# Four-layer transformer: cross attention and mixture-of-experts feed-forward over 1024 tokens

A Trainium2 kernel in raw Bass, and a series of changes to it. Each change is traced through the code, then its result is given.

The kernel keeps the 1024 tokens in `G.X` as eight tiles of 128 rows and runs four layers on them, each an attention block and a feed-forward block. Attention first folds the projection weights with the context into `S` and `PV`, or forms roped scores in `SC`, and then `attend` takes a softmax with its maximum subtracted. The feed-forward blocks stream expert weights through slots in SBUF and accumulate all experts in one PSUM tensor, `o_ps`. The tensor engine does matmuls and transposes, the vector and scalar engines evacuate and combine, the gpsimd engine raises to a power, and the sync queue loads weights. Each hand-over between engines is a semaphore: in many blocks a producer starts with a credit, `done(k)` is the count after item `k` with a credit of 2, and `recycle` clears the semaphores between barriers before layers 2 and 3.

## The inputs

The reference program's inputs, by name, type and shape:

~~~text
x: float32 [4, 256, 256]
ctx_512: float32 [4, 64, 64]
L0_xattn_Wq: float32 [256, 256]
L0_xattn_Wkv_expand: float32 [512, 64]
L0_xattn_Wout: float32 [256, 256]
L0_ffn_wg: float32 [256, 8]
L0_ffn_W: float32 [8, 256, 256]
L0_ffn_b: float32 [8, 256]
L1_xattn_Wq: float32 [2048, 256]
L1_xattn_w_kc_q: float32 [16, 128, 192]
L1_xattn_w_kc_kv: float32 [16, 128, 64]
L1_xattn_W_qr: float32 [16, 192, 64]
L1_xattn_W_kr: float32 [16, 64, 64]
L1_xattn_Wo: float32 [256, 2048]
L1_ffn_w_gate_up: float32 [2048, 256]
L1_ffn_w_proj: float32 [256, 1024]
L2_xattn_Wq: float32 [2048, 256]
L2_xattn_w_kc_q: float32 [16, 128, 192]
L2_xattn_w_kc_kv: float32 [16, 128, 64]
L2_xattn_W_qr: float32 [16, 192, 64]
L2_xattn_W_kr: float32 [16, 64, 64]
L2_xattn_Wo: float32 [256, 2048]
L2_ffn_router_w: float32 [8, 256]
L2_ffn_gate_up_proj: float32 [8, 256, 1024]
L2_ffn_down_proj: float32 [8, 512, 256]
L2_ffn_shared_gate_w: float32 [256, 512]
L2_ffn_shared_up_w: float32 [256, 512]
L2_ffn_shared_down_w: float32 [512, 256]
L3_xattn_Wq: float32 [2048, 256]
L3_xattn_w_kc_q: float32 [16, 128, 192]
L3_xattn_w_kc_kv: float32 [16, 128, 64]
L3_xattn_W_qr: float32 [16, 192, 64]
L3_xattn_W_kr: float32 [16, 64, 64]
L3_xattn_Wo: float32 [256, 2048]
L3_ffn_gate_w: float32 [64, 256]
L3_ffn_gate_bias: float32 [64]
L3_ffn_w_up_shared: float32 [256, 512]
L3_ffn_w_down_shared: float32 [512, 256]
L3_ffn_w1_experts: float32 [64, 256, 128]
L3_ffn_w2_experts: float32 [64, 128, 256]
~~~

## The kernel

This version passes the check below. Parts that the changes do not touch are left out, as marked.

~~~python
from contextlib import ExitStack
import numpy as np
import concourse.bass as bass
from concourse import mybir
ALU = mybir.AluOpType
ACT = mybir.ActivationFunctionType
F32 = mybir.dt.float32
BF16 = mybir.dt.bfloat16
AX_X = mybir.AxisListType.X
P = 128
NB, SEQ, D = 4, 256, 256
TOK = NB * SEQ
NT = TOK // P
KC = D // P
NH, HL = 16, 64
HP = NH // 2
DC = 64
BANK = 512
EPS = 1e-5
BIG = 3.0e38
MARK = -3.3e38
STAGES = 8
def done(k):
    return k + 3
CREDIT = 2
class Chain:
    def __init__(self, eng, sem=None):
        self.eng = eng
    def __call__(self, ins):
        self.eng.drain()
    def step(self, n, per):
        pass
class Semaphores:
    def __init__(self, nc):
        self.nc, self.ctx, self.used = nc, ExitStack(), []
    def new(self, name):
        self.used.append(self.ctx.enter_context(self.nc.semaphore(name)))
        return self.used[-1]
    def recycle(self):
        self.nc.all_engine_barrier()
        for s in self.used:
            self.nc.sync.sem_clear(s)
        self.nc.all_engine_barrier()
        self.ctx.close()
        self.used = []
class Mem:
    sems = None
    def __init__(self, nc, tag):
        self.nc, self.tag, self.ctx = nc, tag, ExitStack()
    def __enter__(self):
        return self
    def __exit__(self, *a):
        return self.ctx.__exit__(*a)
    def sb(self, name, shape, dt=F32):
        return self.ctx.enter_context(self.nc.sbuf_tensor(f"{self.tag}_{name}", shape, dt))
    def ps(self, name, shape, dt=F32):
        return self.ctx.enter_context(self.nc.psum_tensor(f"{self.tag}_{name}", shape, dt))
    def sem(self, name):
        return self.sems.new(f"{self.tag}_{name}")
def pairs(eng, n, body):
    if n > 2:
        with eng.Fori(0, n // 2 - 1) as i:
            for p in range(2):
                body(i * 2 + p, p, i, False)
    for p in range(2):
        body(n - 2 + p, p, n // 2 - 1, p == 1 or None)
def norm_stats(nc, link, x, small):
    link(nc.vector.bn_stats(small[:, 0:6], x))
    return nc.vector.bn_aggr(small[:, 6:8], small[:, 0:6])
def inverse_std(nc, link, small, power):
    link(nc.gpsimd.tensor_tensor(small[:, 8:9], small[:, 7:8], power[:, 1:2], ALU.add))
    return nc.gpsimd.tensor_tensor(small[:, 8:9], small[:, 8:9], power[:, 0:1], ALU.pow)
def normalise(nc, x, xn, small):
    return nc.vector.tensor_scalar(xn, x, small[:, 6:7], small[:, 8:9], ALU.subtract, ALU.mult)
def prepare_context(nc, m, a, G):
    with Mem(nc, "ctx") as t:
# ... lines 77 to 83 left out
        with nc.Block() as block:
            @block.sync
            def _(sp):
                sp.dma_start(G.ident[:], a["c_ident"]).then_inc(loaded, 16)
                sp.dma_start(ctx2[:], a["ctx_512"].rearrange("(c p) d -> p c d", p=P)).then_inc(loaded, 16)
                sp.dma_start(rope[:], a["c_rope_k"].rearrange("c p d -> p c d")).then_inc(loaded, 16)
                for n in range(NT):
                    sp.dma_start(G.X[:, n, :], a["x"].rearrange("(n p) d -> p n d", p=P)[:, n, :]).then_inc(loaded, 16)
            @block.vector
            def _(dve):
                link = Chain(dve, chain)
                dve.wait_ge(loaded, 16 * (3 + NT))
                h = DC // 2
                cos = rope[:, 0:1, :].to_broadcast([P, 2, DC])
                sin = rope[:, 1:2, :].to_broadcast([P, 2, DC])
                nc.vector.tensor_copy(half[:, :, 0:h], ctx2[:, :, h:DC])
                link(nc.vector.tensor_copy(half[:, :, h:DC], ctx2[:, :, 0:h]))
                link(nc.vector.memset(G.kbd[:], 0.0))
                link(nc.vector.memset(G.power[:, 0:1], -0.5))
                link(nc.vector.memset(G.power[:, 1:2], EPS))
                link(nc.vector.tensor_tensor(half[:], half[:], sin, ALU.mult))
                link(nc.vector.tensor_tensor(dup[:, :, 0, :], ctx2[:], cos, ALU.mult))
                link(nc.vector.tensor_tensor(dup[:, :, 0, :], dup[:, :, 0, :], half[:], ALU.add))
                nc.vector.tensor_copy(dup[:, :, 1, :], dup[:, :, 0, :]).then_inc(rows_ready, 1)
                dve.wait_ge(turned, 1)
                nc.vector.tensor_copy(G.ctxT[0:DC].rearrange("p (c x) -> p c x", c=2), ps0[0:DC])
# ... lines 110 to 115 left out
            def _(pe):
                pe.wait_ge(rows_ready, 1)
                for c in range(2):
                    nc.tensor.transpose(ps0[0:DC, c, :], ctx2[:, c, :], G.ident[:])
                for c in range(2):
                    mm = nc.tensor.transpose(ps[:, c, :], dup[:, c].rearrange("p a d -> p (a d)"), G.ident[:])
                mm.then_inc(turned, 1)
def fold_layer0(nc, t, a, G, S, PV):
    with Mem(nc, "fold0") as u:
# ... lines 125 to 133 left out
        with nc.Block() as block:
            @block.sync
            def _(sp):
                sp.dma_start(wkv[:], a["L0_wkvT"]).then_inc(loaded, 16)
                sp.dma_start(wq[:], a["L0_xattn_Wq"].rearrange("(c p) i -> p c i", p=P)).then_inc(loaded, 16)
                sp.dma_start(wout[:], a["L0_woutT"].rearrange("(c p) i -> p c i", p=P)).then_inc(loaded, 16)
                sp.dma_start(mask[:], a["c_head_mask"]).then_inc(loaded, 16)
            @block.tensor
            def _(pe):
                pe.wait_ge(loaded, 64)
                for c in range(4):
                    nc.tensor.matmul(ps[:, c, 0:NB * HL], wkv[:, c * P:(c + 1) * P], G.ctxT[0:DC, :],
                                     start=True, stop=True).then_inc(made, 1)
                n = 0
                for oc in range(2):
                    pe.wait_ge(spread, oc + 1)
                    for ic in range(2):
                        for b in range(NB):
                            if n >= 4:
                                pe.wait_ge(saved, n - 3)
                            nc.tensor.matmul(ps2[:, n % 4, :], wq[:, oc, ic * P:(ic + 1) * P],
                                             bd[:, oc, b].rearrange("p h l -> p (h l)"),
                                             start=True, stop=True).then_inc(mul, 1)
                            n += 1
                for oc in range(2):
                    pe.wait_ge(spread, 3 + oc)
                    for b in range(NB):
                        for q in range(2):
# ... lines 162 to 169 left out
            def _(dve):
                dve.wait_ge(loaded, 64)
                for c in range(4):
                    dve.wait_ge(made, c + 1)
                    nc.vector.tensor_scalar(kvT[:, c, :], ps[:, c, 0:NB * HL], 0.25 if c < 2 else 1.0, None,
                                            ALU.mult).then_inc(kept, 1)
                    dve.wait_ge(kept, c + 1)
                    m3 = mask[:].unsqueeze(2).to_broadcast([P, 8, HL])
                    for b in range(NB):
                        k3 = kvT[:, c, b * HL:(b + 1) * HL].unsqueeze(1).to_broadcast([P, 8, HL])
                        ins = nc.vector.tensor_tensor(bd[:, c, b], k3, m3, ALU.mult)
                    ins.then_inc(spread, 1)
# ... lines 182 to 193 left out
                        for q in range(2):
                            act.wait_ge(mul, n + 1)
                            nc.scalar.copy(PV[:, b, 4 * oc + 2 * q:4 * oc + 2 * q + 2, :],
                                           ps2[:, n % 4, :].rearrange("p (r o) -> p r o", r=2)).then_inc(saved, 1)
                            n += 1
                act.wait_ge(saved, n)
def fold_latent(nc, L, a, G, S, PV):
    C = [0, 512, 768, 896, 1024, 1536]
    with Mem(nc, f"fold{L}") as u:
        wa = u.sb("wa", [P, 2, C[-1]])
        wb = u.sb("wb", [DC, 2, 512])
        krT = u.sb("krT", [P, NB * HL])
        Gw = u.sb("Gw", [P, P])
        MT = u.sb("MT", [P, D])
# ... lines 208 to 217 left out
        with nc.Block() as block:
            @block.sync
            def _(sp):
                with sp.Fori(0, HP // 2) as i:
                    for p in range(2):
                        j = i * 2 + p
                        sp.wait_ge(s_made, done(j - 2))
                        sp.dma_start(wa[:, p, :], a[f"L{L}_wa"][bass.ds(j, 1)].rearrange("j p c -> p (j c)")).then_inc(loaded[p], 16)
                        sp.dma_start(wb[:, p, :], a[f"L{L}_wb"][bass.ds(j, 1)].rearrange("j p c -> p (j c)")).then_inc(loaded[p], 16)
            @block.tensor
            def _(pe):
                for s in (kr_g, n_made, m_made, pv_made, s_made):
                    pe.sem_inc(s, CREDIT)
                with pe.Fori(0, HP // 2) as i:
                    for p in range(2):
# ... lines 233 to 262 left out
                        mm.then_inc(pv_made, 1)
                        pe.wait_ge(m_kept, done(j))
                        pe.wait_ge(s0_kept, done(j - 1))
                        pe.wait_ge(s1_kept, done(j - 1))
                        for ic in range(KC):
                            for h in range(2):
                                mm = nc.tensor.matmul(d_ps[:, h, ic * 256:(ic + 1) * 256], MT[64 * h:64 * h + 64, ic * P:(ic + 1) * P],
                                                      krT[64 * h:64 * h + 64, :], start=True, stop=True)
                        mm.then_inc(s_made, 1)
            def keep_scores(copy, j, h):
                src = d_ps[:, h, :].rearrange("p (c l) -> p c l", l=HL)
                dst = S[:, :, :, bass.ds(j * 2 + h, 1), :].rearrange("p c b h l -> p (c b) (h l)")
                return copy(dst, src)
            @block.scalar
            def _(act):
                for s in (kr_g_kept, m_kept, s0_kept):
                    act.sem_inc(s, CREDIT)
                with act.Fori(0, HP // 2) as i:
                    for p in range(2):
                        j = i * 2 + p
                        act.wait_ge(kr_g, done(j))
                        act.wait_ge(s_made, done(j - 1))
                        nc.scalar.copy(krT[:], ab_ps[:, 0:256])
                        nc.scalar.copy(Gw[:], ab_ps[:, 256:384]).then_inc(kr_g_kept, 1)
                        act.wait_ge(m_made, done(j))
                        nc.scalar.copy(MT[:], c_ps[:, 0:D]).then_inc(m_kept, 1)
                        act.wait_ge(s_made, done(j))
                        keep_scores(nc.scalar.copy, j, 0).then_inc(s0_kept, 1)
            @block.vector
            def _(dve):
                for s in (n_kept, pv_kept, s1_kept):
                    dve.sem_inc(s, CREDIT)
                with dve.Fori(0, HP // 2) as i:
                    for p in range(2):
# ... lines 297 to 301 left out
                        nc.vector.tensor_copy(PV[:, :, bass.ds(j, 1), :].rearrange("p b j o -> p (b j) o"),
                                              f_ps[:].rearrange("p c (b o) -> p (c b) o", b=2)).then_inc(pv_kept, 1)
                        dve.wait_ge(s_made, done(j))
                        keep_scores(nc.vector.tensor_copy, j, 1).then_inc(s1_kept, 1)
def attend(nc, L, G, S, PV, SC=None, causal=None):
    X = G.X
    with Mem(nc, f"att{L}") as u:
        xn = u.sb("xn", [P, 2, D])
        xT = u.sb("xT", [P, 2, D])
        E = u.sb("E", [P, 2, NH, HL])
# ... lines 312 to 323 left out
        with nc.Block() as block:
            @block.tensor
            def _(pe):
# ... lines 327 to 334 left out
                def score(t, p, b):
                    pe.wait_ge(xT_ready, done(t))
                    pe.wait_ge(shifted, done(t - 2))
                    for half in range(2):
                        for c in range(KC):
                            rhs = S[:, c, b, 8 * half:8 * half + 8, :].rearrange("p q h l -> p (q h l)")
                            mm = nc.tensor.matmul(s_ps[:, p, half * BANK:(half + 1) * BANK], xT[:, p, c * P:(c + 1) * P],
                                                  rhs, start=c == 0, stop=c == KC - 1)
                    mm.then_inc(scored, 1)
                if ahead:
                    turn_x(0, 0)
                    turn_x(1, 1)
                    score(0, 0, bass.ds(0, 1))
                def tile(t, p, i, last):
                    if ahead and last is not True:
                        score(t + 1, 1 - p, bass.ds(i + p, 1))
# ... lines 351 to 365 left out
            def _(dve):
# ... lines 367 to 387 left out
                def tile(t, p, i, last):
                    sm.step(t, 4)
                    if ahead:
                        dve.wait_ge(scored, done(t))
                        s = s_ps[:, p, :].rearrange("p (h l) -> p h l", h=NH)
                    else:
# ... lines 394 to 400 left out
                    nc.vector.tensor_tensor(E[:, p], s, mx[:, p, :].unsqueeze(2).to_broadcast([P, NH, HL]),
                                            ALU.subtract).then_inc(shifted, 1)
                    if ahead and last is False:
                        stats(t + 2, p)
# ... lines 405 to 409 left out
                    nc.vector.tensor_tensor(E[:, p], E[:, p], mx[:, p, :].unsqueeze(2).to_broadcast([P, NH, HL]),
                                            ALU.mult).then_inc(probs, 1)
                    add(t)
                pairs(dve, NT, tile)
                dve.wait_ge(added, done(NT - 1))
            @block.gpsimd
            def _(pool):
                if ahead:
                    link = Chain(pool, pool_chain)
                    pool.sem_inc(inv_ready, CREDIT)
                    def invert(t, p, i, last):
                        link.step(t, 1)
                        pool.wait_ge(stats_ready, done(t))
                        inverse_std(nc, link, small[:, p, :], G.power).then_inc(inv_ready, 1)
                    pairs(pool, NT, invert)
            @block.scalar
            def _(act):
                for s in (xT_ready, exped, pT_ready):
                    act.sem_inc(s, CREDIT)
                def keep_x(t, p):
                    act.wait_ge(turned, done(t))
                    act.wait_ge(scored, done(t - 2))
                    nc.scalar.copy(xT[:, p, :], x_ps[:, 0:D]).then_inc(xT_ready, 1)
                if ahead:
                    keep_x(0, 0)
                    keep_x(1, 1)
                def tile(t, p, i, last):
                    act.wait_ge(shifted, done(t))
                    nc.scalar.activation(E[:, p], E[:, p], ACT.Exp).then_inc(exped, 1)
                    act.wait_ge(p_turned, done(t))
                    act.wait_ge(attended, done(t - 2))
                    nc.scalar.copy(pT[:, p], p_ps[:]).then_inc(pT_ready, 1)
                    if ahead and last is False:
                        keep_x(t + 2, p)
                pairs(act, NT, tile)
def roped_scores(nc, a, G, XT, SC, PV):
    C = [0, 512, 1024, 1152, 1664, 2048]
    with Mem(nc, "fold1") as u:
# ... lines 448 to 453 left out
        M = u.sb("M", [P, 2, KC, 2, P])
# ... lines 455 to 465 left out
        with nc.Block() as block:
            @block.sync
            def _(sp):
                sp.dma_start(tab[:], a["c_rope_q"]).then_inc(tab_loaded, 16)
                with sp.Fori(0, HP // 2) as i:
                    for p in range(2):
                        j = i * 2 + p
                        sp.wait_ge(scored, j * 4 + 5)
                        sp.dma_start(wa[:, p, :], a["L1_wa"][bass.ds(j, 1)].rearrange("j p c -> p (j c)")).then_inc(loaded[p], 16)
                        sp.dma_start(wb[:, p, :], a["L1_wb"][bass.ds(j, 1)].rearrange("j p c -> p (j c)")).then_inc(loaded[p], 16)
            @block.tensor
            def _(pe):
                pe.sem_inc(pv_made, 4)
                pe.sem_inc(scored, 9)
# ... lines 480 to 482 left out
                with pe.Fori(0, HP // 2) as i:
                    for p in range(2):
# ... lines 485 to 496 left out
                        for r in range(2):
# ... lines 498 to 522 left out
                            for half in range(2):
                                pe.wait_ge(roped, done(h * 4 + 2 * half + 1))
                                for t in range(4 * half, 4 * half + 4):
                                    b = t // 2
                                    for s in range(3):
                                        mm = nc.tensor.matmul(s_ps[:, t, :], y[:, s, t * P:(t + 1) * P], W2[:, r, s, b * HL:(b + 1) * HL],
                                                              start=s == 0, stop=s == 2)
                                mm.then_inc(scored, 1)
            @block.scalar
            def _(act):
                for s in (kn_kept, m_kept, w_kept, sc_kept, pv_kept):
                    act.sem_inc(s, CREDIT)
                with act.Fori(0, HP // 2) as i:
                    for p in range(2):
# ... lines 537 to 540 left out
                        nc.scalar.copy(krT[:], kn_ps[:, 0:256])
                        nc.scalar.copy(Nw[:], kn_ps[:, 256:512]).then_inc(kn_kept, 1)
                        for r in range(2):
                            h = j * 2 + r
                            act.wait_ge(m_made, done(h))
                            act.wait_ge(qb_made, h * 4 + 4)
                            nc.scalar.copy(M[:, r].rearrange("p i q x -> p i (q x)"), m_ps[:]).then_inc(m_kept, 1)
                            act.wait_ge(w_made, done(h))
                            act.wait_ge(scored, h * 2 + 7)
                            nc.scalar.copy(W2[:, r], w_ps[:, 0:3]).then_inc(w_kept, 1)
                            act.wait_ge(pv_made, j * 2 + r + 5)
                            nc.scalar.copy(PV[:, 2 * r:2 * r + 2, bass.ds(j, 1), :].rearrange("p b j o -> p (b j) o"), f_ps[:]).then_inc(pv_kept, 1)
                            act.wait_ge(scored, h * 2 + 11)
                            nc.scalar.copy(SC[:, :, bass.ds(h, 1), :].rearrange("p t h l -> p (t h) l"), s_ps[:]).then_inc(sc_kept, 1)
            @block.vector
            def _(dve):
                dve.sem_inc(roped, CREDIT)
                dve.wait_ge(tab_loaded, 16)
                with dve.Fori(0, HP // 2) as i:
                    for p in range(2):
                        for r in range(2):
                            h = i * 4 + p * 2 + r
                            for n in range(4):
# ... lines 564 to 566 left out
                                if qc == 0:
                                    dve.wait_ge(scored, h * 2 + 8 + half)
                                for s in ((0, 1) if qc == 0 else (2,)):
                                    v = q_ps[:, qc, :].rearrange("p (b t) -> p b t", b=2)
# ... lines 571 to 573 left out
def quantise(nc, a, gu_dst, down_dst):
    CH = 12
    with Mem(nc, "quant") as u:
        w = u.sb("w", [P, CH, BANK])
        ones = u.sb("ones", [P, P], BF16)
        wb = u.sb("wb", [P, 2, BANK], BF16)
        ab = u.sb("ab", [P, 2, BANK], BF16)
        sc = u.sb("sc", [P, BANK], BF16)
        yb = u.sb("yb", [P, BANK], BF16)
        edge = u.sb("edge", [P, BANK])
        tb = u.sb("tb", [P, BANK], BF16)
        res = u.sb("res", [P, 2, BANK], BF16)
        ps = u.ps("ps", [P, 2, BANK])
        loaded, ready, summed, quantised, widened, stored = (u.sem(n) for n in ("loaded", "ready", "summed", "quantised", "widened", "stored"))
        with nc.Block() as block:
            @block.sync
            def _(sp):
                sp.dma_start(w[:, 0:8].rearrange("p (e c) x -> p e c x", e=2), a["L1_gu"].rearrange("e c p k g f -> p e c (k g f)")).then_inc(loaded, 16)
                sp.dma_start(w[:, 8:12].rearrange("p c x -> p (c x)").rearrange("p (e c x) -> p e c x", e=2, c=4),
                             a["L1_down"].rearrange("e c p o -> p e c o")).then_inc(loaded, 16)
                sp.wait_ge(widened, CH)
                sp.dma_start(gu_dst.rearrange("e c p k g f -> p e c (k g f)"), w[:, 0:8].rearrange("p (e c) x -> p e c x", e=2)).then_inc(stored, 16)
                sp.dma_start(down_dst.rearrange("e c p o -> p e c o"),
                             w[:, 8:12].rearrange("p c x -> p (c x)").rearrange("p (e c x) -> p e c x", e=2, c=4)).then_inc(stored, 16)
                sp.wait_ge(stored, 32)
            @block.tensor
            def _(pe):
                for n in range(CH):
                    pe.wait_ge(ready, n + 1)
                    nc.tensor.matmul(ps[:, n % 2, :], ones[:], ab[:, n % 2, :], start=True, stop=True).then_inc(summed, 1)
            @block.vector
            def _(dve):
                link = Chain(dve)
                nc.vector.memset(ones[:], 0.0)
                dve.drain()
                nc.vector.memset(ones[0:64, 0:64], 1.0)
                nc.vector.memset(ones[64:P, 64:P], 1.0)
                def start(n):
                    link(nc.vector.tensor_copy(wb[:, n % 2, :], w[:, n, :]))
                    nc.vector.scalar_tensor_tensor(out=ab[:, n % 2, :], in0=wb[:, n % 2, :], scalar=-1.0, in1=wb[:, n % 2, :],
                                                   op0=ALU.mult, op1=ALU.max).then_inc(ready, 1)
                dve.wait_ge(loaded, 32)
                start(0)
                for n in range(CH):
                    if n + 1 < CH:
                        start(n + 1)
                    dve.wait_ge(summed, n + 1)
                    if n >= 2:
                        dve.wait_ge(widened, n - 1)
                    b = wb[:, n % 2, :]
                    link(nc.vector.tensor_scalar(sc[:], ps[:, n % 2, :], 1.0 / 64, 1e-8, ALU.mult, ALU.max))
                    link(nc.vector.tensor_scalar(edge[:], sc[:], 257.0 / 512, None, ALU.mult))
                    nc.vector.tensor_tensor(tb[:], b, edge[:], ALU.is_gt)
                    link(nc.vector.scalar_tensor_tensor(out=yb[:], in0=b, scalar=-1.0, in1=edge[:], op0=ALU.mult, op1=ALU.is_gt))
                    link(nc.vector.tensor_tensor(tb[:], yb[:], tb[:], ALU.subtract))
                    link(nc.vector.tensor_tensor(yb[:], tb[:], sc[:], ALU.mult))
                    link(nc.vector.tensor_tensor(yb[:], yb[:], b, ALU.add))
                    link(nc.vector.tensor_tensor(res[:, n % 2, :], b, yb[:], ALU.subtract))
                    nc.vector.memset(tb[:, 0:1], 0.0).then_inc(quantised, 1)
            @block.scalar
            def _(act):
                for n in range(CH):
                    act.wait_ge(quantised, n + 1)
                    nc.scalar.copy(w[:, n, :], res[:, n % 2, :]).then_inc(widened, 1)
def rms_scale(nc, G, squares, inv):
    H1 = 1024
    with Mem(nc, "rms") as u:
# ... lines 641 to 644 left out
        with nc.Block() as block:
            @block.vector
            def _(dve):
                nc.vector.memset(ones[:], 1.0).then_inc(ready, 1)
                dve.wait_ge(summed, 1)
                nc.vector.tensor_scalar(inv[:], ps[:], 1.0 / H1, float(np.finfo(np.float32).eps), ALU.mult, ALU.add).then_inc(scaled, 1)
            @block.tensor
            def _(pe):
                pe.wait_ge(ready, 1)
                for t in range(NT):
                    mm = nc.tensor.matmul(ps[:, t:t + 1], squares[:, t * P:(t + 1) * P], ones[:], start=True, stop=True)
                mm.then_inc(summed, 1)
            @block.gpsimd
            def _(pool):
                pool.wait_ge(scaled, 1)
                nc.gpsimd.tensor_tensor(inv[:], inv[:], G.power[:, 0:1].to_broadcast([P, NT]), ALU.pow).then_inc(raised, 1)
                pool.wait_ge(raised, 1)
def normalise_all(nc, tag, G, XT):
    with Mem(nc, tag) as u:
        small = u.sb("small", [P, NT, 9])
# ... lines 665 to 667 left out
        with nc.Block() as block:
            @block.vector
            def _(dve):
                for t in range(NT):
                    nc.vector.bn_stats(small[:, t, 0:6], G.X[:, t, :])
                dve.drain()
                for t in range(NT):
                    ins = nc.vector.bn_aggr(small[:, t, 6:8], small[:, t, 0:6])
                ins.then_inc(stats_ready, 1)
                dve.wait_ge(inv_ready, 1)
                for t in range(NT):
                    normalise(nc, G.X[:, t, :], xn[:, t, :], small[:, t, :]).then_inc(normed, 1)
            @block.gpsimd
            def _(pool):
                pool.wait_ge(stats_ready, 1)
                inv = small[:, :, 8]
                nc.gpsimd.tensor_tensor(inv, small[:, :, 7], G.power[:, 1:2].to_broadcast([P, NT]), ALU.add)
                pool.drain()
                nc.gpsimd.tensor_tensor(inv, inv, G.power[:, 0:1].to_broadcast([P, NT]), ALU.pow).then_inc(inv_ready, 1)
            @block.tensor
            def _(pe):
                for t in range(NT):
                    pe.wait_ge(normed, t + 1)
                    for c in range(KC):
                        mm = nc.tensor.transpose(ps[:, t, c * P:(c + 1) * P], xn[:, t, c * P:(c + 1) * P], G.ident[:])
                    mm.then_inc(turned, 1)
            @block.scalar
            def _(act):
                for t in range(NT):
                    act.wait_ge(turned, t + 1)
                    nc.scalar.copy(XT[:, :, t * P:(t + 1) * P], ps[:, t, 0:D].rearrange("p (c x) -> p c x", c=KC)).then_inc(kept, 1)
                act.wait_ge(kept, NT)
def route(nc, tag, G, XT, w_dram, rows, E, extra, kind, bias_dram=None):
    GR, GS = 8, E // 8
# ... lines 702 to 735 left out
            def _(sp):
                sp.dma_start(w[:], w_dram.rearrange("(c p) e -> p c e", p=P)).then_inc(loaded, 16)
                if bias_dram is not None:
                    sp.dma_start(bias[:], bias_dram.partition_broadcast(P)).then_inc(loaded, 16)
                sp.wait_ge(kept, 2)
                sp.dma_start(rows[0:E + extra, :], rt[:]).then_inc(stored, 16)
                sp.wait_ge(stored, 16)
            @block.tensor
            def _(pe):
                pe.wait_ge(loaded, 16 if bias_dram is None else 32)
                for t in range(NT):
                    for c in range(KC):
                        mm = nc.tensor.matmul(ps[:, t, :], XT[:, c, t * P:(t + 1) * P], w[:, c, :], start=c == 0, stop=c == KC - 1)
                mm.then_inc(logits, 1)
                pe.wait_ge(combined, 1)
                for t in range(NT):
                    mm = nc.tensor.transpose(rps[:, t * P:(t + 1) * P], sel[:, t, :], G.ident[:])
                mm.then_inc(turned, 1)
            @block.scalar
            def _(act):
                act.wait_ge(shifted, 1)
                nc.scalar.activation(val[:], val[:], ACT.Exp).then_inc(exped, 1)
# ... lines 758 to 813 left out
            def _(act):
                for h in range(2):
                    for c in range(KC):
                        nc.scalar.copy(ot[:, c, h * BANK:(h + 1) * BANK], o_ps[:, c, h * BANK:(h + 1) * BANK]).then_inc(kept, 1)
            @block.tensor
            def _(pe):
                for t in range(NT):
                    pe.wait_ge(kept, 2 if t < NT // 2 else 4)
                    if t >= 4:
                        pe.wait_ge(added, t - 3)
                    for c in range(KC):
                        mm = nc.tensor.transpose(t_ps[:, t % 4, c * P:(c + 1) * P], ot[:, c, t * P:(t + 1) * P], G.ident[:])
                    mm.then_inc(turned, 1)
            @block.vector
            def _(dve):
                for t in range(NT):
                    dve.wait_ge(turned, t + 1)
                    y = t_ps[:, t % 4, 0:D]
                    if scale_of is None:
                        nc.vector.tensor_tensor(G.X[:, t, :], G.X[:, t, :], y, ALU.add).then_inc(added, 1)
                    else:
                        nc.vector.scalar_tensor_tensor(out=G.X[:, t, :], in0=y, scalar=scale_of[:, t:t + 1], in1=G.X[:, t, :],
                                                       op0=ALU.mult, op1=ALU.add).then_inc(added, 1)
                dve.wait_ge(added, NT)
def linear_experts(nc, a, G, XT, rows, o_ps):
    E = 8
# ... lines 840 to 849 left out
            def _(sp):
                sp.dma_start(b_sb[:], a["L0_ffn_b"]).then_inc(first, 16)
                sp.dma_start(comb[:], rows[0:E, :]).then_inc(first, 16)
                with sp.Fori(0, E // 2) as i:
                    for p in range(2):
                        e = i * 2 + p
                        sp.wait_ge(used, done(e - 2))
                        sp.dma_start(w[:, p], a["L0_w"][bass.ds(e, 1)].rearrange("e p c o -> p (e c) o")).then_inc(loaded[p], 16)
                        sp.dma_start(cb[:, p], rows[bass.ds(e, 1), :].partition_broadcast(P).rearrange("p e t -> p (e t)")).then_inc(loaded[p], 16)
            @block.vector
            def _(dve):
                dve.sem_inc(scaled, CREDIT)
                with dve.Fori(0, E // 2) as i:
                    for p in range(2):
                        e = i * 2 + p
                        dve.wait_ge(loaded[p], (i + 1) * 32)
                        dve.wait_ge(used, done(e - 2))
                        for c in range(KC):
                            ins = nc.vector.tensor_tensor(xs[:, p, c, :], XT[:, c, :], cb[:, p, :], ALU.mult)
                        ins.then_inc(scaled, 1)
# ... lines 870 to 877 left out
                def expert(e, p, i, last):
                    pe.wait_ge(loaded[p], (i + 1) * 32)
                    pe.wait_ge(scaled, done(e))
                    for h in range(2):
                        for oc in range(KC):
                            for c in range(KC):
                                mm = nc.tensor.matmul(o_ps[:, oc, h * BANK:(h + 1) * BANK], w[:, p, c, oc * P:(oc + 1) * P],
                                                      xs[:, p, c, h * BANK:(h + 1) * BANK], start=False,
                                                      stop=last is True and c == KC - 1, skip_group_check=True)
                    mm.then_inc(used, 1)
                pairs(pe, E, expert)
                pe.wait_ge(used, done(E - 1))
def glu_experts(nc, L, E, G, XT, gu_dram, down_dram, rows, o_ps, squares=None):
    FC = 4
    with Mem(nc, f"glu{L}") as u:
# ... lines 893 to 906 left out
        with nc.Block() as block:
            @block.sync
            def _(sp):
                with sp.Fori(0, E) as e:
                    if rows is not None:
                        sp.wait_ge(scaled, e * 2 + 1)
                        sp.dma_start(cb[:, 0, :], rows[bass.ds(e, 1), :].partition_broadcast(P).rearrange("p e t -> p (e t)")).then_inc(cb_loaded, 16)
                    for c in range(FC):
                        sp.wait_ge(folded, e * 8 - 8 + 4 + c + 1 + 8)
                        sp.dma_start(wg[:, c], gu_dram[bass.ds(e, 1), c].rearrange("e p k g f -> p (e k) g f")).then_inc(loaded[c], 16)
                        sp.dma_start(wd[:, c], down_dram[bass.ds(e, 1), c].rearrange("e p o -> p (e o)")).then_inc(loaded[c], 16)
            @block.tensor
            def _(pe):
# ... lines 920 to 926 left out
                def make(e, q):
# ... lines 928 to 937 left out
                    mm.then_inc(hidden, 1)
                def fold(e, q, last):
                    s, h, c = e * 8 + q, q // FC, q % FC
                    pe.wait_ge(gated, done(s))
                    for oc in range(KC):
                        mm = nc.tensor.matmul(o_ps[:, oc, h * BANK:(h + 1) * BANK], wd[:, c, oc * P:(oc + 1) * P], hid[:, q % 2, :],
                                              start=False, stop=last and c == FC - 1, skip_group_check=True)
                    mm.then_inc(folded, 1)
                def expert(e, last):
                    for q in range(8):
                        if q < 7:
                            make(e, q + 1)
                        elif not last:
                            make(e + 1, 0)
                        fold(e, q, last)
# ... lines 953 to 955 left out
                expert(E - 1, True)
                pe.wait_ge(folded, 8 * E + 8)
            @block.scalar
            def _(act):
# ... lines 960 to 972 left out
            def _(dve):
# ... lines 974 to 979 left out
                def scale(e, h):
# ... lines 981 to 985 left out
                    ins.then_inc(scaled, 1)
                def expert(e, last):
                    for q in range(8):
                        s, h = e * 8 + q, q // FC
                        dve.wait_ge(silued, done(s))
                        dve.wait_ge(folded, s + 7)
                        nc.vector.tensor_tensor(hid[:, q % 2, :], sg[:, q % 2, :], g_ps[:, q % 2, 1, :], ALU.mult).then_inc(gated, 1)
                        if squares is not None:
                            dve.wait_ge(squared, done(s))
# ... lines 995 to 1002 left out
                if rows is not None:
                    scale(0, 0)
                with dve.Fori(0, E - 1) as e:
                    expert(e, False)
                expert(E - 1, True)
def relu2_experts(nc, E, G, XT, w1_dram, w2_dram, rows, o_ps):
    with Mem(nc, "moe") as u:
        w1 = u.sb("w1", [P, 2, KC, P])
        w2 = u.sb("w2", [P, 2, D])
        cb = u.sb("cb", [P, 2, TOK])
        r = u.sb("r", [P, 2, TOK])
        v = u.sb("v", [P, 2, TOK])
        zero = u.sb("zero", [P, BANK])
        h_ps = u.ps("h_ps", [P, 2, TOK])
        zeroed, hidden, relued, weighted, acted, folded = (u.sem(n) for n in ("zeroed", "hidden", "relued", "weighted", "acted", "folded"))
        loaded = [u.sem("loaded0"), u.sem("loaded1")]
        with nc.Block() as block:
            @block.sync
            def _(sp):
                with sp.Fori(0, E // 2) as i:
                    for p in range(2):
                        e = i * 2 + p
                        sp.wait_ge(folded, done(e - 2))
                        sp.dma_start(w1[:, p], w1_dram[bass.ds(e, 1)].rearrange("e p c f -> p (e c) f")).then_inc(loaded[p], 16)
                        sp.dma_start(w2[:, p], w2_dram[bass.ds(e, 1)].rearrange("e p o -> p (e o)")).then_inc(loaded[p], 16)
                        sp.dma_start(cb[:, p], rows[bass.ds(e, 1), :].partition_broadcast(P).rearrange("p e t -> p (e t)")).then_inc(loaded[p], 16)
            @block.tensor
            def _(pe):
                pe.sem_inc(hidden, CREDIT)
                pe.sem_inc(folded, CREDIT)
                pe.wait_ge(zeroed, 1)
                for oc in range(KC):
                    for h in range(2):
                        nc.tensor.matmul(o_ps[:, oc, h * BANK:(h + 1) * BANK], zero[:, 0:P], zero[:],
                                         start=True, stop=False, skip_group_check=True)
                def make(e, p, n):
                    pe.wait_ge(loaded[p], n)
                    pe.wait_ge(relued, done(e - 2))
                    for k in range(KC):
                        for h in range(2):
                            mm = nc.tensor.matmul(h_ps[:, p, h * BANK:(h + 1) * BANK], w1[:, p, k, :], XT[:, k, h * BANK:(h + 1) * BANK],
                                                  start=k == 0, stop=k == KC - 1)
                    mm.then_inc(hidden, 1)
                def expert(e, p, i, last):
                    if last is not True:
                        make(e + 1, 1 - p, (i + 1 + p) * 48)
                    pe.wait_ge(acted, done(e))
                    for oc in range(KC):
                        for h in range(2):
                            mm = nc.tensor.matmul(o_ps[:, oc, h * BANK:(h + 1) * BANK], w2[:, p, oc * P:(oc + 1) * P],
                                                  r[:, p, h * BANK:(h + 1) * BANK], start=False, stop=last is True, skip_group_check=True)
                    mm.then_inc(folded, 1)
                make(0, 0, 48)
                pairs(pe, E, expert)
                pe.wait_ge(folded, done(E - 1))
            @block.scalar
            def _(act):
                act.sem_inc(relued, CREDIT)
                with act.Fori(0, E // 2) as i:
                    for p in range(2):
                        e = i * 2 + p
                        act.wait_ge(hidden, done(e))
                        act.wait_ge(folded, done(e - 2))
                        nc.scalar.activation(r[:, p, :], h_ps[:, p, :], ACT.Relu).then_inc(relued, 1)
            @block.vector
            def _(dve):
                nc.vector.memset(zero[:], 0.0).then_inc(zeroed, 1)
                dve.sem_inc(weighted, CREDIT)
                dve.sem_inc(acted, CREDIT)
                with dve.Fori(0, E // 2) as i:
                    for p in range(2):
                        e = i * 2 + p
                        dve.wait_ge(loaded[p], (i + 1) * 48)
                        dve.wait_ge(relued, done(e))
                        nc.vector.tensor_tensor(v[:, p, :], r[:, p, :], cb[:, p, :], ALU.mult).then_inc(weighted, 1)
                        dve.wait_ge(weighted, done(e))
                        nc.vector.tensor_tensor(r[:, p, :], r[:, p, :], v[:, p, :], ALU.mult).then_inc(acted, 1)
def program(nc, a, out):
    sems = Mem.sems = Semaphores(nc)
    G = Mem(nc, "g")
    with G:
        G.ident = G.sb("ident", [P, P])
        G.power = G.sb("power", [P, 2])
        G.X = G.sb("X", [P, NT, D])
        G.ctxT = G.sb("ctxT", [DC, NB * HL])
# ... lines 1088 to 1090 left out
        with Mem(nc, "L0a") as m:
            S = m.sb("S", [P, KC, NB, NH, HL])
            PV = m.sb("PV", [P, NB, HP, D])
            causal = m.sb("causal", [P, HL])
            cl = m.sem("cl")
            nc.sync.dma_start(causal[:], a["c_causal"]).then_inc(cl, 16)
            nc.vector.wait_ge(cl, 16)
            fold_layer0(nc, m, a, G, S, PV)
            attend(nc, 0, G, S, PV, causal=causal)
        rows = nc.dram_tensor("route_rows", (72, TOK), F32, kind="Internal").ap()
        if STAGES > 1:
            with Mem(nc, "L0f") as m:
                XT = m.sb("XT", [P, KC, TOK])
# ... lines 1104 to 1109 left out
        if STAGES > 2:
            with Mem(nc, "L1a") as m:
                SC = m.sb("SC", [P, NT, NH, HL])
                PV = m.sb("PV", [P, NB, HP, D])
                with Mem(nc, "L1x") as x:
                    XT = x.sb("XT", [P, KC, TOK])
# ... lines 1116 to 1118 left out
        if STAGES > 3:
            gu = nc.dram_tensor("L1_gu_q", a["L1_gu"].shape, F32, kind="Internal").ap()
            down = nc.dram_tensor("L1_down_q", a["L1_down"].shape, F32, kind="Internal").ap()
            quantise(nc, a, gu, down)
            with Mem(nc, "L1f") as m:
                XT = m.sb("XT", [P, KC, TOK])
# ... lines 1125 to 1127 left out
                with Mem(nc, "L1o") as o:
                    o_ps = o.ps("o", [P, KC, TOK])
                    glu_experts(nc, 1, 2, G, XT, gu, down, None, o_ps, squares)
                    rms_scale(nc, G, squares, inv)
                    add_transposed(nc, "t1", G, o_ps, inv)
        for L, n in ((2, 4), (3, 6)):
            sems.recycle()
            if STAGES > n:
                with Mem(nc, f"L{L}a") as m:
                    S = m.sb("S", [P, KC, NB, NH, HL])
                    PV = m.sb("PV", [P, NB, HP, D])
                    fold_latent(nc, L, a, G, S, PV)
                    attend(nc, L, G, S, PV)
            if STAGES > n + 1:
                with Mem(nc, f"L{L}f") as m:
                    XT = m.sb("XT", [P, KC, TOK])
# ... lines 1144 to 1155 left out
        written = G.sem("written")
        nc.sync.dma_start(out.rearrange("(n p) d -> p n d", p=P), G.X[:]).then_inc(written, 16)
        nc.sync.wait_ge(written, 16)
def rope_tables(length, dim):
    inv = (1.0 / 10000.0 ** (np.arange(0, dim, 2, dtype=np.float32) / np.float32(dim))).astype(np.float32)
# ... lines 1161 to 1220 left out
def kernel(**inputs):
# ... lines 1222 to 1225 left out
    for name, value in lay_out({k: np.asarray(v) for k, v in inputs.items()}).items():
        value = np.ascontiguousarray(value)
        arrays[f"in_{name}"] = value
        aps[name] = nc.dram_tensor(f"in_{name}", value.shape, mybir.dt.from_np(value.dtype), kind="ExternalInput").ap()
    out = nc.dram_tensor("out_0", (TOK, D), F32, kind="ExternalOutput").ap()
# ... lines 1231 to 1234 left out
~~~

## The check

Each version is built for the chip and then run in the instruction-level simulator with its race detector on. The run must end, and the outputs must be finite and agree with the reference within bounds. A version can fail by a data race (a PSUM bank conflict among them), a semaphore race, a deadlock, NaN or inf, wrong values, a read of memory that it has not written, or a refusal by the build. The simulator fills memory that was never written with NaN and refuses most reads of bytes that still belong to an earlier tile.

## Change 1, to the kernel above

This one passes the check and is taken as given; a later change starts from it.

~~~diff
--- before.py
+++ after.py
@@ -1006,10 +1006,11 @@
                     expert(e, False)
                 expert(E - 1, True)
 def relu2_experts(nc, E, G, XT, w1_dram, w2_dram, rows, o_ps):
+    SL = 4
     with Mem(nc, "moe") as u:
-        w1 = u.sb("w1", [P, 2, KC, P])
-        w2 = u.sb("w2", [P, 2, D])
-        cb = u.sb("cb", [P, 2, TOK])
+        w1 = u.sb("w1", [P, SL, KC, P])
+        w2 = u.sb("w2", [P, SL, D])
+        cb = u.sb("cb", [P, SL, TOK])
         r = u.sb("r", [P, 2, TOK])
         v = u.sb("v", [P, 2, TOK])
         zero = u.sb("zero", [P, BANK])
~~~

## Change 2, on top of change 1

~~~diff
--- before.py
+++ after.py
@@ -1016,46 +1016,53 @@
         zero = u.sb("zero", [P, BANK])
         h_ps = u.ps("h_ps", [P, 2, TOK])
         zeroed, hidden, relued, weighted, acted, folded = (u.sem(n) for n in ("zeroed", "hidden", "relued", "weighted", "acted", "folded"))
-        loaded = [u.sem("loaded0"), u.sem("loaded1")]
+        loaded = [u.sem(f"loaded{s}") for s in range(SL)]
         with nc.Block() as block:
             @block.sync
             def _(sp):
-                with sp.Fori(0, E // 2) as i:
-                    for p in range(2):
-                        e = i * 2 + p
-                        sp.wait_ge(folded, done(e - 2))
+                with sp.Fori(0, E // SL) as i:
+                    for p in range(SL):
+                        e = i * SL + p
+                        sp.wait_ge(folded, e + 1)
                         sp.dma_start(w1[:, p], w1_dram[bass.ds(e, 1)].rearrange("e p c f -> p (e c) f")).then_inc(loaded[p], 16)
                         sp.dma_start(w2[:, p], w2_dram[bass.ds(e, 1)].rearrange("e p o -> p (e o)")).then_inc(loaded[p], 16)
                         sp.dma_start(cb[:, p], rows[bass.ds(e, 1), :].partition_broadcast(P).rearrange("p e t -> p (e t)")).then_inc(loaded[p], 16)
             @block.tensor
             def _(pe):
                 pe.sem_inc(hidden, CREDIT)
-                pe.sem_inc(folded, CREDIT)
+                pe.sem_inc(folded, SL)
                 pe.wait_ge(zeroed, 1)
                 for oc in range(KC):
                     for h in range(2):
                         nc.tensor.matmul(o_ps[:, oc, h * BANK:(h + 1) * BANK], zero[:, 0:P], zero[:],
                                          start=True, stop=False, skip_group_check=True)
-                def make(e, p, n):
-                    pe.wait_ge(loaded[p], n)
+                def make(e, s, n):
+                    pe.wait_ge(loaded[s], n)
                     pe.wait_ge(relued, done(e - 2))
                     for k in range(KC):
                         for h in range(2):
-                            mm = nc.tensor.matmul(h_ps[:, p, h * BANK:(h + 1) * BANK], w1[:, p, k, :], XT[:, k, h * BANK:(h + 1) * BANK],
+                            mm = nc.tensor.matmul(h_ps[:, s % 2, h * BANK:(h + 1) * BANK], w1[:, s, k, :], XT[:, k, h * BANK:(h + 1) * BANK],
                                                   start=k == 0, stop=k == KC - 1)
                     mm.then_inc(hidden, 1)
-                def expert(e, p, i, last):
-                    if last is not True:
-                        make(e + 1, 1 - p, (i + 1 + p) * 48)
-                    pe.wait_ge(acted, done(e))
-                    for oc in range(KC):
-                        for h in range(2):
-                            mm = nc.tensor.matmul(o_ps[:, oc, h * BANK:(h + 1) * BANK], w2[:, p, oc * P:(oc + 1) * P],
-                                                  r[:, p, h * BANK:(h + 1) * BANK], start=False, stop=last is True, skip_group_check=True)
-                    mm.then_inc(folded, 1)
+                def experts(i, last):
+                    for s in range(SL):
+                        e = i * SL + s
+                        if s < SL - 1:
+                            make(e + 1, s + 1, i * 48 + 48)
+                        elif not last:
+                            make(e + 1, 0, i * 48 + 96)
+                        pe.wait_ge(acted, done(e))
+                        for oc in range(KC):
+                            for h in range(2):
+                                mm = nc.tensor.matmul(o_ps[:, oc, h * BANK:(h + 1) * BANK], w2[:, s, oc * P:(oc + 1) * P],
+                                                      r[:, s % 2, h * BANK:(h + 1) * BANK], start=False,
+                                                      stop=last and s == SL - 1, skip_group_check=True)
+                        mm.then_inc(folded, 1)
                 make(0, 0, 48)
-                pairs(pe, E, expert)
-                pe.wait_ge(folded, done(E - 1))
+                with pe.Fori(0, E // SL - 1) as i:
+                    experts(i, False)
+                experts(E // SL - 1, True)
+                pe.wait_ge(folded, E + SL)
             @block.scalar
             def _(act):
                 act.sem_inc(relued, CREDIT)
@@ -1070,12 +1077,12 @@
                 nc.vector.memset(zero[:], 0.0).then_inc(zeroed, 1)
                 dve.sem_inc(weighted, CREDIT)
                 dve.sem_inc(acted, CREDIT)
-                with dve.Fori(0, E // 2) as i:
-                    for p in range(2):
-                        e = i * 2 + p
-                        dve.wait_ge(loaded[p], (i + 1) * 48)
+                with dve.Fori(0, E // SL) as i:
+                    for s in range(SL):
+                        e, p = i * SL + s, s % 2
+                        dve.wait_ge(loaded[s], (i + 1) * 48)
                         dve.wait_ge(relued, done(e))
-                        nc.vector.tensor_tensor(v[:, p, :], r[:, p, :], cb[:, p, :], ALU.mult).then_inc(weighted, 1)
+                        nc.vector.tensor_tensor(v[:, p, :], r[:, p, :], cb[:, s, :], ALU.mult).then_inc(weighted, 1)
                         dve.wait_ge(weighted, done(e))
                         nc.vector.tensor_tensor(r[:, p, :], r[:, p, :], v[:, p, :], ALU.mult).then_inc(acted, 1)
 def program(nc, a, out):
~~~

The change runs `relu2_experts` over four weight slots with one `loaded` semaphore each, and raises the initial credit of `folded` to `SL`. Two things are to be checked: whether `sp.wait_ge(folded, e + 1)` holds each refill until expert `e - 4` has released its slot, and whether `act.wait_ge(folded, done(e - 2))` orders the write of `r` after the matmuls reading expert `e - 2`.

`folded` starts at `SL` = 4 and gains 1 per expert, so it stands at e + 1 when expert e - 4 has been folded. `sp.wait_ge(folded, e + 1)` asks for that count before it refills slot `e % 4`. That fold reads `w2`, and `make(e - 4)` precedes it on the tensor queue. It also follows `pe.wait_ge(acted, done(e))` for its own expert, hence the vector engine's read of `cb`. All three buffers of the slot are free.

`act.wait_ge(folded, done(e - 2))` asks for the same e + 1, which proves only the fold of e - 4, while `r[:, p, :]` was last read by the fold of e - 2. The line before it is `act.wait_ge(hidden, done(e))`, and `hidden` reaches e + 3 when `make(e)` ends.

`make(e)` is issued in the body of expert e - 1, after the fold of e - 2. The Trainium skill's page "TensorE: Matmul & The Clock Gate" says that matmuls start and complete in program order, so that fold has finished and `r` is written safely.

Verdict: it passes the check.

Result: the version passed the check.

## Change 3, to the kernel above

~~~diff
--- before.py
+++ after.py
@@ -19,7 +19,7 @@
 EPS = 1e-5
 BIG = 3.0e38
 MARK = -3.3e38
-STAGES = 8
+STAGES = 3
 def done(k):
     return k + 3
 CREDIT = 2
@@ -30,21 +30,7 @@
         self.eng.drain()
     def step(self, n, per):
         pass
-class Semaphores:
-    def __init__(self, nc):
-        self.nc, self.ctx, self.used = nc, ExitStack(), []
-    def new(self, name):
-        self.used.append(self.ctx.enter_context(self.nc.semaphore(name)))
-        return self.used[-1]
-    def recycle(self):
-        self.nc.all_engine_barrier()
-        for s in self.used:
-            self.nc.sync.sem_clear(s)
-        self.nc.all_engine_barrier()
-        self.ctx.close()
-        self.used = []
 class Mem:
-    sems = None
     def __init__(self, nc, tag):
         self.nc, self.tag, self.ctx = nc, tag, ExitStack()
     def __enter__(self):
@@ -56,7 +42,7 @@
     def ps(self, name, shape, dt=F32):
         return self.ctx.enter_context(self.nc.psum_tensor(f"{self.tag}_{name}", shape, dt))
     def sem(self, name):
-        return self.sems.new(f"{self.tag}_{name}")
+        return self.ctx.enter_context(self.nc.semaphore(f"{self.tag}_{name}"))
 def pairs(eng, n, body):
     if n > 2:
         with eng.Fori(0, n // 2 - 1) as i:
@@ -266,12 +252,12 @@
                         pe.wait_ge(s1_kept, done(j - 1))
                         for ic in range(KC):
                             for h in range(2):
-                                mm = nc.tensor.matmul(d_ps[:, h, ic * 256:(ic + 1) * 256], MT[64 * h:64 * h + 64, ic * P:(ic + 1) * P],
+                                mm = nc.tensor.matmul(d_ps[:, ic, h * 256:(h + 1) * 256], MT[64 * h:64 * h + 64, ic * P:(ic + 1) * P],
                                                       krT[64 * h:64 * h + 64, :], start=True, stop=True)
                         mm.then_inc(s_made, 1)
-            def keep_scores(copy, j, h):
-                src = d_ps[:, h, :].rearrange("p (c l) -> p c l", l=HL)
-                dst = S[:, :, :, bass.ds(j * 2 + h, 1), :].rearrange("p c b h l -> p (c b) (h l)")
+            def keep_scores(copy, j, ic):
+                src = d_ps[:, ic, :].rearrange("p (h b l) -> p h b l", h=2, b=NB)
+                dst = S[:, ic, :, bass.ds(j * 2, 2), :].rearrange("p b h l -> p h b l")
                 return copy(dst, src)
             @block.scalar
             def _(act):
@@ -470,7 +456,7 @@
                 with sp.Fori(0, HP // 2) as i:
                     for p in range(2):
                         j = i * 2 + p
-                        sp.wait_ge(scored, j * 4 + 5)
+                        sp.wait_ge(scored, j * 4 + 1)
                         sp.dma_start(wa[:, p, :], a["L1_wa"][bass.ds(j, 1)].rearrange("j p c -> p (j c)")).then_inc(loaded[p], 16)
                         sp.dma_start(wb[:, p, :], a["L1_wb"][bass.ds(j, 1)].rearrange("j p c -> p (j c)")).then_inc(loaded[p], 16)
             @block.tensor
@@ -580,7 +566,6 @@
         ab = u.sb("ab", [P, 2, BANK], BF16)
         sc = u.sb("sc", [P, BANK], BF16)
         yb = u.sb("yb", [P, BANK], BF16)
-        edge = u.sb("edge", [P, BANK])
         tb = u.sb("tb", [P, BANK], BF16)
         res = u.sb("res", [P, 2, BANK], BF16)
         ps = u.ps("ps", [P, 2, BANK])
@@ -610,8 +595,7 @@
                 nc.vector.memset(ones[64:P, 64:P], 1.0)
                 def start(n):
                     link(nc.vector.tensor_copy(wb[:, n % 2, :], w[:, n, :]))
-                    nc.vector.scalar_tensor_tensor(out=ab[:, n % 2, :], in0=wb[:, n % 2, :], scalar=-1.0, in1=wb[:, n % 2, :],
-                                                   op0=ALU.mult, op1=ALU.max).then_inc(ready, 1)
+                    nc.vector.tensor_scalar(ab[:, n % 2, :], wb[:, n % 2, :], 0.0, None, ALU.abs_max).then_inc(ready, 1)
                 dve.wait_ge(loaded, 32)
                 start(0)
                 for n in range(CH):
@@ -622,10 +606,9 @@
                         dve.wait_ge(widened, n - 1)
                     b = wb[:, n % 2, :]
                     link(nc.vector.tensor_scalar(sc[:], ps[:, n % 2, :], 1.0 / 64, 1e-8, ALU.mult, ALU.max))
-                    link(nc.vector.tensor_scalar(edge[:], sc[:], 257.0 / 512, None, ALU.mult))
-                    nc.vector.tensor_tensor(tb[:], b, edge[:], ALU.is_gt)
-                    link(nc.vector.scalar_tensor_tensor(out=yb[:], in0=b, scalar=-1.0, in1=edge[:], op0=ALU.mult, op1=ALU.is_gt))
-                    link(nc.vector.tensor_tensor(tb[:], yb[:], tb[:], ALU.subtract))
+                    link(nc.vector.tensor_tensor(yb[:], b, sc[:], ALU.divide))
+                    link(nc.vector.tensor_scalar(tb[:], yb[:], 0.5, None, ALU.is_gt))
+                    link(nc.vector.scalar_tensor_tensor(out=tb[:], in0=yb[:], scalar=-0.5, in1=tb[:], op0=ALU.is_lt, op1=ALU.subtract))
                     link(nc.vector.tensor_tensor(yb[:], tb[:], sc[:], ALU.mult))
                     link(nc.vector.tensor_tensor(yb[:], yb[:], b, ALU.add))
                     link(nc.vector.tensor_tensor(res[:, n % 2, :], b, yb[:], ALU.subtract))
@@ -1078,7 +1061,6 @@
                         dve.wait_ge(weighted, done(e))
                         nc.vector.tensor_tensor(r[:, p, :], r[:, p, :], v[:, p, :], ALU.mult).then_inc(acted, 1)
 def program(nc, a, out):
-    sems = Mem.sems = Semaphores(nc)
     G = Mem(nc, "g")
     with G:
         G.ident = G.sb("ident", [P, P])
@@ -1131,7 +1113,6 @@
                     rms_scale(nc, G, squares, inv)
                     add_transposed(nc, "t1", G, o_ps, inv)
         for L, n in ((2, 4), (3, 6)):
-            sems.recycle()
             if STAGES > n:
                 with Mem(nc, f"L{L}a") as m:
                     S = m.sb("S", [P, KC, NB, NH, HL])
~~~

The change sets `STAGES` to 3, removes `Semaphores`, lowers a `scored` wait in `roped_scores`, and rewrites the `d_ps` layout and `quantise` arithmetic. Two things are to be checked: whether each semaphore that `Mem.sem` hands out starts at zero without `recycle`, and whether `sp.wait_ge(scored, j * 4 + 1)` holds the refill of `wa` and `wb` until pair `j - 2` has been read.

`Mem.sem` now enters `nc.semaphore` in the block's own context, and no printed `sem_clear` remains. A value left over from an earlier block could not make a `wait_ge` pass later, so nothing at this place can strengthen the second one.

The tensor engine opens with `pe.sem_inc(scored, 9)` and adds 2 per head, 4 per pair. Pair j - 2 has been read when `scored` is 9 + 4(j - 1) = 4j + 5. The new wait is 4j + 1, one whole pair less. For j = 2 it asks for 9, which is the credit alone.

The sync queue can therefore issue pair 2's load into `wa[:, 0, :]` while pair 0's load of that slot is still in flight and unread. No wait on `loaded[0]` stands between them. The Trainium skill's page "DMA: Bandwidth & Descriptors" says that sharing a queue does not order two DMAs' writes, so the writes race. `STAGES = 3` also leaves layer 1's feed-forward block and layers 2 and 3 out of `out`, but the output is compared only after the run, and the race comes in layer 1's attention.

Verdict: it fails with a data race.

Result: the version failed with a data race.

~~~text
RaceCondition: Single-core race (core 0)
WRITE(fold1_wa) without proper synchronization with prior op WRITE(fold1_wa) that updates fold1_loaded0 to 16, but this WRITE only waited on fold1_loaded0 >= 0. Both are SDMA packets (numbered per (queue, engine) ring, over the whole run, in the order their producers registered them): prior is packets on HWDGE queue of SP (qSPDynamicHW) engines 0,1,2,3,4,5,6,7,8,9,10,11,12,13,14,15 (#37 on engine 0); current is packets on HWDGE queue of SP (qSPDynamicHW) engines 0,1,2,3,4,5,6,7,8,9,10,11,12,13,14,15 (#41 on engine 0): same ring (engine 0), but no packet from #37 up to (not including) #41 carri [cut]
[cut]
~~~

## Change 4, on top of change 2

~~~diff
--- before.py
+++ after.py
@@ -1070,7 +1070,7 @@
                     for p in range(2):
                         e = i * 2 + p
                         act.wait_ge(hidden, done(e))
-                        act.wait_ge(folded, done(e - 2))
+                        act.wait_ge(folded, e + 3)
                         nc.scalar.activation(r[:, p, :], h_ps[:, p, :], ACT.Relu).then_inc(relued, 1)
             @block.vector
             def _(dve):
~~~

The change makes the scalar engine in `relu2_experts` wait for `folded` to reach `e + 3` instead of `done(e - 2)` before its Relu. Two things are to be checked: whether `e + 3`, with the credit of `SL`, means that the matmuls reading `r` for expert `e - 2` have finished, and whether the tensor engine can raise `folded` that far without first needing `relued` or `acted` for expert `e`.

`folded` starts at `SL` = 4 and gains 1 with the last matmul of each expert's fold, so after the fold of expert k it stands at k + 5. The new wait for e + 3 is met when k = e - 2. Slot `e % 2` of `r` was last read by that fold, and matmuls complete in program order, so all four of its matmuls have finished before the Relu overwrites `r[:, p, :]`. Experts 0 and 1 ask for 3 and 4, which the credit covers; their slots have no earlier reader.

On the tensor queue the order is `make(0)`, `make(1)`, fold 0, `make(2)`, fold 1 and so on. Everything up to fold e - 2 needs `acted` for experts up to e - 2, and `relued` for experts up to e - 3 through `pe.wait_ge(relued, done(e - 2))` in `make(e - 1)`.

Those counts come from Relus and multiplies of experts before e. For e = 2 the wait is 5, and of these fold 0 needs expert 0's Relu and its two multiplies. The loads for experts up to e - 1 ask `folded` for at most e, the fold of e - 5. No wait leads back to expert e's own Relu, so the count is always reached.

Verdict: it passes the check.

Result: the version passed the check.
